# A change to a kernel

A Trainium2 kernel in raw Bass. Each change is traced through the code before it is run; then its result is given, and at the end why.

## The inputs

The reference program's inputs, by name, type and shape:

~~~text
x: float32 [6250, 256]
src: int32 [100000]
dst: int32 [100000]
edge_attr_128: float32 [100000, 128]
L0_gnn_W_edge: float32 [128, 256]
L0_gnn_b_edge: float32 [256]
L0_gnn_W1: float32 [256, 256]
L0_gnn_b1: float32 [256]
L0_gnn_W2: float32 [256, 256]
L0_gnn_b2: float32 [256]
L0_gnn_eps: float32 []
L0_gnn_gamma: float32 [256]
L0_gnn_beta: float32 [256]
L0_mix_Wqkv: float32 [768, 256]
L0_mix_ln1_g: float32 [256]
L0_mix_ln1_b: float32 [256]
L0_mix_W1: float32 [256, 256]
L0_mix_b1: float32 [256]
L0_mix_W2: float32 [256, 256]
L0_mix_b2: float32 [256]
L0_mix_ln2_g: float32 [256]
L0_mix_ln2_b: float32 [256]
L0_ffn_W_gat: float32 [256, 16]
L0_ffn_att_src: float32 [4, 4]
L0_ffn_att_dst: float32 [4, 4]
L0_ffn_b_gat: float32 [16]
L0_ffn_ln_gamma: float32 [16]
L0_ffn_ln_beta: float32 [16]
L0_ffn_W1: float32 [4, 256, 512]
L0_ffn_b1: float32 [4, 512]
L0_ffn_W2: float32 [4, 512, 256]
L0_ffn_b2: float32 [4, 256]
L0_ffn_edge_index: int32 [2, 131072]
~~~

## The kernel

This version passes the check below. Parts that the changes do not touch are left out, as marked.

~~~python
import numpy as np
import concourse.bass as bass
from concourse import mybir
from contextlib import ExitStack
F32 = mybir.dt.float32
BF16 = mybir.dt.bfloat16
I32 = mybir.dt.int32
ALU = mybir.AluOpType
ACT = mybir.ActivationFunctionType
AX = mybir.AxisListType.X
P = 128
N_NODES = 6250
C = 256
KC = C // P
# ... lines 15 to 17 left out
NT = -(-N_NODES // P)
NPAD = NT * P
ST = 7
STEPS = NT // ST
SN = ST * P
HN = SN // 2
LN_EPS = 1e-5
HD = 32
HH = P // HD
EXPERTS = 4
HEADS = 4
GF = HEADS * EXPERTS
FF = 512
FC = FF // P
ROW = GF + HEADS
BIG = 1.0e30
class Chain:
    def __init__(self, eng, sem, base=0):
        self.eng, self.sem, self.base, self.n = eng, sem, base, 0
    def add(self, ins):
        self.n += 1
        ins.then_inc(self.sem, 1)
    def wait(self):
        self.eng.wait_ge(self.sem, self.base + self.n)
    def __call__(self, ins):
        self.add(ins)
        self.wait()
class Program:
    def __init__(self, nc, args, stack):
        self.nc, self.a, self.stack = nc, args, stack
        self.turns = stack.enter_context(nc.semaphore("turns"))
        self.sems = []
    def sem(self, name):
        self.sems.append(self.nc.alloc_semaphore(name=name))
        return self.sems[-1]
# ... lines 53 to 58 left out
    def keep(self, name, shape, dtype=F32):
        return self.stack.enter_context(self.nc.sbuf_tensor(name, shape, dtype))
def node_rows(ap, i):
    return ap[bass.ds(i * SN, SN), :].rearrange("(j p) c -> p j c", p=P)
def feat_cols(ap, i):
    return ap[:, :, bass.ds(i * SN, SN)].rearrange("h p n -> p h n")
def setup(pg):
    nc, a = pg.nc, pg.a
    pg.ident = pg.keep("ident", [P, P])
    pg.ones_row = pg.keep("ones_row", [1, P])
    pg.zeros = pg.keep("zeros", [P, 512])
    pg.headmask = pg.keep("headmask", [P, HH])
    pg.valid = pg.keep("valid", [P, NT])
    pg.kv_blocks = pg.keep("kv_blocks", [P, KC, P + HH])
    pg.first = pg.keep("first", [P, NT], I32)
    pg.last = pg.keep("last", [P, NT], I32)
    pg.starts = pg.keep("starts", [P, NT, 8])
    pg.sums = pg.keep("sums", [P, NT, ROW])
    pg.gate = pg.keep("gate", [P, NT, EXPERTS])
    pg.xpad = pg.dram("xpad", [NPAD, C]).ap()
    pg.xn_d = pg.dram("xn_d", [NPAD, C]).ap()
    pg.xb_d = pg.dram("xb_d", [NPAD, C]).ap()
    pg.xT_d = pg.dram("xT_d", [KC, P, NPAD]).ap()
    pg.mix_d = pg.dram("mix_d", [NPAD, C]).ap()
    pg.x2_d = pg.dram("x2_d", [NPAD, C]).ap()
    pg.x3T_d = pg.dram("x3T_d", [KC, P, NPAD]).ap()
# ... lines 85 to 110 left out
def norm_statistics(nc, dve, ch, turns, rows, stats, mv, var, var_ready, std, std_ready, count):
    for j in range(ST):
        ch.add(nc.vector.bn_stats(out=stats[:, j, :], in_=rows[:, j, :]))
    ch.wait()
    dve.sem_inc(turns, 1)
    for j in range(ST):
        ch.add(nc.vector.bn_aggr(out=mv[:, j, :], in_=stats[:, j, :]))
    ch.wait()
    nc.vector.tensor_scalar_add(var[:, :], mv[:, :, 1], LN_EPS).then_inc(var_ready, 1)
    dve.wait_ge(std_ready, count)
    ch(nc.vector.reciprocal(var[:, :], std[:, :]))
NORM_STEPS = 2 * ST + 1
def normalise(nc, ch, out, rows, mv, rstd):
    for j in range(ST):
        ch.add(nc.vector.tensor_scalar(out=out[:, j, :], in0=rows[:, j, :], scalar1=mv[:, j, 0:1],
                                       scalar2=rstd[:, j:j + 1], op0=ALU.subtract, op1=ALU.mult))
    ch.wait()
UNITS = [(q, min(4, KC * ST - q)) for q in range(0, KC * ST, 4)]
NU = len(UNITS)
# ... lines 130 to 137 left out
def copy_blocks(nc, act, out, tp, tp_ready, tp_free, out_ready, count):
    flat = out[:, :, :].rearrange("p h n -> p (h n)")
    for u, (q0, nq) in enumerate(UNITS):
        act.wait_ge(tp_ready, count + u + 1)
        nc.scalar.activation(flat[:, q0 * P:(q0 + nq) * P], tp[u % 2][:, 0:nq * P], ACT.Copy).then_inc(tp_free, 1)
    act.wait_ge(tp_free, count + NU + 2)
    act.sem_inc(out_ready, 1)
def stage_norm(pg):
    nc, a = pg.nc, pg.a
    with ExitStack() as st:
        sb = lambda n, s, d=F32: st.enter_context(nc.sbuf_tensor("n_" + n, s, d))
        pb = lambda n, s, d=F32: st.enter_context(nc.psum_tensor("n_" + n, s, d))
        x_in, xn, xb = sb("x_in", [P, ST, C]), sb("xn", [P, ST, C]), sb("xb", [P, ST, C])
        xT = sb("xT", [P, KC, SN])
        b_edge = sb("b_edge", [P, C])
        wkv = sb("wkv", [P, KC, 2 * C])
        stats, mv = sb("stats", [P, ST, 6]), sb("mv", [P, ST, 2])
        std, rstd = sb("std", [P, ST]), sb("rstd", [P, ST])
        kneg, kexp, kf = (sb(n, [P, ST, C]) for n in ("kneg", "kexp", "kf"))
        vf = sb("vf", [P, ST, KC, P + 1])
        tp = [pb(f"tp{i}", [P, 512]) for i in range(2)]
# ... lines 159 to 162 left out
        w_ready, steps = pg.sem("n_w_ready"), pg.sem("n_steps")
        var_ready, std_ready = pg.sem("n_var_ready"), pg.sem("n_std_ready")
        xn_ready, xn_free = pg.sem("n_xn_ready"), pg.sem("n_xn_free")
        stored = pg.sem("n_stored")
        tp_ready, tp_free = pg.sem("n_tp_ready"), pg.sem("n_tp_free")
        xT_ready, xT_free, xT_stored = pg.sem("n_xT_ready"), pg.sem("n_xT_free"), pg.sem("n_xT_stored")
# ... lines 169 to 172 left out
        with nc.Block() as block:
# ... lines 174 to 194 left out
            def _(dve):
                dve.sem_inc(rows_free, 1)
                dve.wait_ge(w_ready, 32)
                K = NORM_STEPS + ST
# ... lines 199 to 283 left out
def scatter_batches(pg, pool, name, first, count, ready=None):
# ... lines 285 to 307 left out
def stage_sort(pg):
    nc, a = pg.nc, pg.a
    pg.sorted_d = pg.dram("sorted_d", [P * RUN, 1], I32).ap()
    lo_d = pg.dram("lo_d", [G_EDGES], BF16).ap()
    with ExitStack() as st:
        sb = lambda n, s, d=F32: st.enter_context(nc.sbuf_tensor("s_" + n, s, d))
        pb = lambda n, s, d=F32: st.enter_context(nc.psum_tensor("s_" + n, s, d))
# ... lines 315 to 322 left out
        before = sb("before", [P, P])
# ... lines 324 to 335 left out
        tp = [pb(f"tp{i}", [P, 512]) for i in range(2)]
# ... lines 337 to 339 left out
        loaded, steps, const = pg.sem("s_loaded"), pg.sem("s_steps"), pg.sem("s_const")
        keys_ready, src_ready = pg.sem("s_keys_ready"), pg.sem("s_src_ready")
        lo_stored = pg.sem("s_lo_stored")
        tp_ready, tp_free, cols_ready = pg.sem("s_tp_ready"), pg.sem("s_tp_free"), pg.sem("s_cols_ready")
# ... lines 344 to 354 left out
        with nc.Block() as block:
# ... lines 356 to 385 left out
            def _(dve):
# ... lines 387 to 428 left out
                def prepare(ch, n, b, turn):
                    dve.wait_ge(sets_used, n + 1)
                    one_hots(b, n * GB)
                    dve.wait_ge(row_ready[b], turn * 16 + 16)
# ... lines 433 to 438 left out
                    nc.vector.tensor_tensor(out=same[b][:, :, :], in0=same[b][:, :, :],
                                            in1=before_b[:, :].unsqueeze(1).to_broadcast([P, GB, P]),
                                            op=ALU.mult).then_inc(sets_ready, 1)
# ... lines 442 to 447 left out
                K = 4
# ... lines 449 to 462 left out
            def _(act):
                act.sem_inc(tp_free, 2)
                n = 0
                for dst in (src_col, lo_col, hi_col):
                    for b in range(GR):
                        act.wait_ge(tp_ready, n + 1)
                        nc.scalar.activation(dst[:, :].rearrange("p (r b) -> p b r", b=GR)[:, b, :], tp[n % 2][:, 0:P],
                                             ACT.Copy).then_inc(tp_free, 1)
                        n += 1
                act.wait_ge(tp_free, n + 2)
# ... lines 473 to 478 left out
            def _(pe):
# ... lines 480 to 483 left out
                for src in (src_f, lo_f, hi_f):
                    for b in range(GR):
                        pe.wait_ge(tp_free, n + 1)
                        nc.tensor.transpose(tp[n % 2][:, 0:P], src[:, b * P:(b + 1) * P], pg.ident[:, :]).then_inc(tp_ready, 1)
# ... lines 488 to 517 left out
EB = 8
# ... lines 519 to 529 left out
def stage_edges(pg):
    nc, a = pg.nc, pg.a
    with ExitStack() as st:
        sb = lambda n, s, d=F32: st.enter_context(nc.sbuf_tensor("e_" + n, s, d))
        pb = lambda n, s, d=F32: st.enter_context(nc.psum_tensor("e_" + n, s, d))
# ... lines 535 to 549 left out
        tp = [pb(f"tp{h}", [P, EB // 2, P]) for h in range(2)]
        pre = [pb(f"pre{q}", [P, 2, C]) for q in range(EQ)]
        part = [pb(f"part{b}", [P, 2, KC, WIN]) for b in range(2)]
        idx_init, idx_loaded, w_ready = pg.sem("e_idx_init"), pg.sem("e_idx_loaded"), pg.sem("e_w_ready")
        steps, src_ready, dst_fixed = pg.sem("e_steps"), pg.sem("e_src_ready"), pg.sem("e_dst_fixed")
# ... lines 555 to 560 left out
        tp_ready, eaT_ready, pre_ready = pg.sem("e_tp_ready"), pg.sem("e_eaT_ready"), pg.sem("e_pre_ready")
# ... lines 562 to 564 left out
        with nc.Block() as block:
            @block.sync
            def _(sp):
                sp.dma_start(w_edge[:, :], a["w_edge"]).then_inc(w_ready, 16)
# ... lines 569 to 573 left out
                def load(i, b, tail):
                    sp.wait_ge(tp_ready, (i * 2 + b) * 2 + 2)
                    if tail:
                        rows = a["edge_attr"][E_FULL * P * EB:N_EDGES, :].rearrange("(p t) d -> p t d", t=EB)
                        sp.dma_start(ea[b][0:E_TAIL, :, :], rows).then_inc(ea_ready[b], 16)
                    else:
                        rows = a["edge_attr"][bass.ds((i * 2 + b) * (P * EB), P * EB), :].rearrange("(p t) d -> p t d", t=EB)
                        sp.dma_start(ea[b][:, :, :], rows).then_inc(ea_ready[b], 16)
# ... lines 582 to 587 left out
            def _(pool):
# ... lines 589 to 597 left out
                with pool.Fori(0, EG // 2) as i:
# ... lines 599 to 609 left out
            def _(act):
                act.sem_inc(eaT_ready, 2)
                def copy_attributes(g, b):
                    for h in range(2):
                        act.wait_ge(tp_ready, g * 2 + h + 5)
                        nc.scalar.activation(eaT[b][:, h * EQ:(h + 1) * EQ, :], tp[h][:, :, :], ACT.Copy).then_inc(eaT_ready, 1)
# ... lines 616 to 622 left out
                with act.Fori(0, EG // 2 - 1) as i:
# ... lines 624 to 629 left out
            def _(dve):
                ch = Chain(dve, steps)
# ... lines 632 to 654 left out
                ch(nc.vector.tensor_tensor_scan(out=more_sum[:, :], data0=pg.ones_row[:, 0:EG], data1=more[:, :], initial=0.0,
                                                op0=ALU.mult, op1=ALU.add))
# ... lines 657 to 663 left out
                def one_hot(out, g, node):
                    return nc.vector.tensor_tensor(
                        out=out[:, :, :], in0=nodes[:, bass.ds(node, WIN)].unsqueeze(1).to_broadcast([P, EB, WIN]),
                        in1=dst_f[:, bass.ds(g, 1), :].rearrange("p o t -> p (o t)").unsqueeze(2).to_broadcast([P, EB, WIN]),
# ... lines 668 to 671 left out
                def messages(g, b, turn):
                    dve.wait_ge(gathered[b], turn * (16 * EB) + 16 * EB)
# ... lines 674 to 683 left out
                def finish_group(g, b, next_messages=None):
# ... lines 685 to 694 left out
                    dve.sem_inc(pg.turns, 1)
                    with dve.If(further > 0):
                        with dve.Fori(0, further) as j:
                            dve.wait_ge(summedx, before + j + 1)
                            dve.sem_inc(pg.turns, 1)
# ... lines 700 to 706 left out
                with dve.Fori(0, EG // 2 - 1) as i:
# ... lines 708 to 715 left out
            def _(pe):
                pe.sem_inc(tp_ready, 4)
# ... lines 718 to 726 left out
                pe.wait_ge(w_ready, 16)
                def turn_attributes(i, b):
                    g = i * 2 + b
                    pe.wait_ge(ea_ready[b], i * 16 + 16)
                    for h in range(2):
                        pe.wait_ge(eaT_ready, g * 2 + h + 1)
                        for t in range(EQ):
                            last = nc.tensor.transpose(tp[h][:, t, :], ea[b][:, h * EQ + t, :], pg.ident[:, :])
                        last.then_inc(tp_ready, 1)
# ... lines 736 to 746 left out
                def sum_group(g, b):
# ... lines 748 to 758 left out
                    with pe.If(further > 0):
                        with pe.Fori(0, further) as j:
# ... lines 761 to 767 left out
                turn_attributes(0, 1)
                project(0, 0)
                with pe.Fori(0, EG // 2 - 1) as i:
                    for b in range(2):
                        project(i * 2 + (b + 1), 1 - b)
                        sum_group(i * 2 + b, b)
                        turn_attributes(i + 1, b)
                project(EG - 1, 1)
                sum_group(EG - 2, 0)
                sum_group(EG - 1, 1)
def row_of(ap, n):
    return ap.rearrange("(o c) -> o c", o=1).to_broadcast([P, n])
def col_of(ap):
# ... lines 781 to 796 stand in the diff
        sb = lambda n, s, d=F32: st.enter_context(nc.sbuf_tensor("m_" + n, s, d))
        pb = lambda n, s, d=F32: st.enter_context(nc.psum_tensor("m_" + n, s, d))
        wq, w1, w2 = (sb(n, [P, KC, C]) for n in ("wq", "w1", "w2"))
        b1 = sb("b1", [P, KC])
        b2, g1, be1, g2, be2 = (sb(n, [P, C]) for n in ("b2", "g1", "be1", "g2", "be2"))
# ... lines 802 to 807 stand in the diff
        fm = [pb(f"fm{i}", [P, HN]) for i in range(2)]
# ... lines 809 to 817 stand in the diff
        tp_ready, tp_free, x1T_ready = pg.sem("m_tp_ready"), pg.sem("m_tp_free"), pg.sem("m_x1T_ready")
        hT_ready, yp_ready, yp_free = pg.sem("m_hT_ready"), pg.sem("m_yp_ready"), pg.sem("m_yp_free")
        out_ready, out_stored, out_free = pg.sem("m_out_ready"), pg.sem("m_out_stored"), pg.sem("m_out_free")
        with nc.Block() as block:
            @block.sync
            def _(sp):
                sp.dma_start(wq[:, :, :], weights_of(a["mix_wqkvT"][:, 0:C])).then_inc(w_ready, 16)
                sp.dma_start(w1[:, :, :], weights_of(a["mix_w1T"])).then_inc(w_ready, 16)
                sp.dma_start(w2[:, :, :], weights_of(a["mix_w2T"])).then_inc(w_ready, 16)
                with nc.allow_non_contiguous_dma(reason="two vectors of 256"):
# ... lines 828 to 871 stand in the diff
                        for c in range(KC):
# ... lines 873 to 956 stand in the diff
    with ExitStack() as st:
        sb = lambda n, s, d=F32: st.enter_context(nc.sbuf_tensor("g_" + n, s, d))
        pb = lambda n, s, d=F32: st.enter_context(nc.psum_tensor("g_" + n, s, d))
        h2T = sb("h2T", [P, KC, NPAD])
        w1, w2 = sb("w1", [P, KC, C]), sb("w2", [P, KC, C])
        b1, b2, gamma, beta = (sb(n, [P, KC]) for n in ("b1", "b2", "gamma", "beta"))
        gain = sb("gain", [P, 1])
        scale, shift = sb("scale", [P, KC]), sb("shift", [P, KC])
        bstats, bmv, bvar, bstd = sb("bstats", [P, KC, 2 * STEPS, 6]), sb("bmv", [P, KC, 2]), sb("bvar", [P, KC]), sb("bstd", [P, KC])
        h0T = sb("h0T", [P, KC, SN])
        xT, hT = sb("xT", [P, KC, SN]), sb("hT", [P, KC, SN])
        fm = [pb(f"fm{i}", [P, HN]) for i in range(2)]
        tp = [pb(f"tp{i}", [P, 512]) for i in range(2)]
        tb = [pb(f"tb{i}", [P, 512]) for i in range(2)]
        gp = pb("gp", [P, ST, GF])
        w_ready, loaded, xT_free = pg.sem("g_w_ready"), pg.sem("g_loaded"), pg.sem("g_xT_free")
        steps, h0_ready, h0_used = pg.sem("g_steps"), pg.sem("g_h0_ready"), pg.sem("g_h0_used")
        bvar_ready = pg.sem("g_bvar_ready")
        fm_ready, fm_free, hT_ready, h2_ready = pg.sem("g_fm_ready"), pg.sem("g_fm_free"), pg.sem("g_hT_ready"), pg.sem("g_h2_ready")
        loops_out = pg.sem("g_loops_out")
        with nc.Block() as block:
# ... lines 978 to 984 left out
            def _(sp):
                sp.dma_start(w1[:, :, :], weights_of(a["gnn_w1"])).then_inc(w_ready, 16)
                sp.dma_start(w2[:, :, :], weights_of(a["gnn_w2"])).then_inc(w_ready, 16)
                with nc.allow_non_contiguous_dma(reason="vectors of 256"):
                    for d, v in ((b1, "gnn_b1"), (b2, "gnn_b2"), (gamma, "gnn_gamma"), (beta, "gnn_beta")):
                        sp.dma_start(d[:, :], col_of(a[v])).then_inc(w_ready, 16)
                sp.dma_start(gain[:, :], a["gnn_eps"].to_broadcast([P, 1])).then_inc(w_ready, 16)
                with sp.Fori(0, STEPS) as i:
                    sp.wait_ge(xT_free, i + 1)
                    sp.dma_start(xT[:, :, :], feat_cols(pg.xT_d, i)).then_inc(loaded, 16)
            @block.vector
            def _(dve):
                dve.sem_inc(xT_free, 1)
                dve.wait_ge(w_ready, 7 * 16)
                ch = Chain(dve, steps)
                ch(nc.vector.tensor_scalar_add(gain[:, :], gain[:, :], 1.0))
                with dve.Fori(0, STEPS) as i:
                    dve.wait_ge(loaded, i * 16 + 16)
                    dve.wait_ge(h0_used, i + 1)
                    nc.vector.scalar_tensor_tensor(out=h0T[:, :, :], in0=xT[:, :, :], scalar=gain[:, 0:1],
                                                   in1=pg.agg[:, :, bass.ds(i * SN, SN)], op0=ALU.mult, op1=ALU.add
                                                   ).then_inc(h0_ready, 1)
                    dve.wait_ge(h0_ready, i + 1)
                    dve.sem_inc(xT_free, 1)
                dve.wait_ge(h2_ready, 4 * STEPS)
                for m in range(KC):
                    for k in range(2 * STEPS):
                        ch.add(nc.vector.bn_stats(out=bstats[:, m, k, :], in_=h2T[:, m, k * HN:min((k + 1) * HN, N_NODES)]))
# ... lines 1013 to 1018 left out
                dve.wait_ge(h2_ready, 4 * STEPS + 1)
                ch(nc.vector.reciprocal(bvar[:, :], bstd[:, :]))
                ch(nc.vector.tensor_tensor(out=scale[:, :], in0=bvar[:, :], in1=gamma[:, :], op=ALU.mult))
                ch(nc.vector.tensor_tensor(out=shift[:, :], in0=bmv[:, :, 0], in1=scale[:, :], op=ALU.mult))
                ch(nc.vector.tensor_tensor(out=shift[:, :], in0=beta[:, :], in1=shift[:, :], op=ALU.subtract))
            @block.scalar
            def _(act):
                act.sem_inc(fm_free, 2)
                act.wait_ge(w_ready, 7 * 16)
                with act.Fori(0, STEPS) as i:
                    for n in range(4):
                        m, h = n // 2, n % 2
                        act.wait_ge(fm_ready, i * 8 + n + 1)
                        nc.scalar.activation(hT[:, m, h * HN:(h + 1) * HN], fm[n % 2][:, :], ACT.Relu,
                                             bias=b1[:, m:m + 1]).then_inc(fm_free, 1)
                    act.wait_ge(fm_free, i * 8 + 6)
                    act.sem_inc(hT_ready, 1)
                    for n in range(4):
                        m, h = n // 2, n % 2
                        act.wait_ge(fm_ready, i * 8 + n + 5)
                        nc.scalar.activation(h2T[:, m, bass.ds(i * SN + h * HN, HN)], fm[n % 2][:, :], ACT.Identity,
                                             bias=b2[:, m:m + 1]).then_inc(fm_free, 1)
                    act.wait_ge(fm_free, i * 8 + 10)
                    act.sem_inc(h2_ready, 4)
                act.wait_ge(bvar_ready, 1)
                nc.scalar.activation(bstd[:, :], bvar[:, :], ACT.Sqrt).then_inc(h2_ready, 1)
            @block.tensor
            def _(pe):
                pe.sem_inc(h0_used, 1)
# ... lines 1048 to 1057 stand in the diff
        wg = sb("wg", [P, KC, GF])
        att_s, att_d = sb("att_s", [P, GF]), sb("att_d", [P, GF])
        trow, prod = sb("trow", [P, ST, ROW]), sb("prod", [P, ST, GF])
        w3_ready, in_ready, x_in_free = pg.sem("j_w_ready"), pg.sem("j_in_ready"), pg.sem("j_x_in_free")
        jsteps, rT_ready, rT_used = pg.sem("j_steps"), pg.sem("j_rT_ready"), pg.sem("j_rT_used")
        bp_ready, bp_free = pg.sem("j_bp_ready"), pg.sem("j_bp_free")
        var_ready, std_ready, x2_ready, x3_ready = pg.sem("j_var_ready"), pg.sem("j_std_ready"), pg.sem("j_x2_ready"), pg.sem("j_x3_ready")
        out_free, stored = pg.sem("j_out_free"), pg.sem("j_stored")
        tq_ready, tq_free, x3T_ready = pg.sem("j_tq_ready"), pg.sem("j_tq_free"), pg.sem("j_x3T_ready")
        gp_ready, trow_ready = pg.sem("j_gp_ready"), pg.sem("j_trow_ready")
        with nc.Block() as block:
            @block.sync
            def _(sp):
                sp.dma_start(wg[:, :, :], weights_of(a["w_gat"])).then_inc(w3_ready, 16)
                sp.dma_start(att_s[:, :], row_of(a["att_src"].rearrange("h e -> (h e)"), GF)).then_inc(w3_ready, 16)
                sp.dma_start(att_d[:, :], row_of(a["att_dst"].rearrange("h e -> (h e)"), GF)).then_inc(w3_ready, 16)
                with sp.Fori(0, STEPS) as i:
                    sp.wait_ge(x_in_free, i + 1)
                    sp.dma_start(x_in[:, :, :], node_rows(pg.xpad, i)).then_inc(in_ready, 16)
                    sp.dma_start(mix[:, :, :], node_rows(pg.mix_d, i)).then_inc(in_ready, 16)
            @block.gpsimd
            def _(pool):
                pool.sem_inc(out_free, 1)
                with pool.Fori(0, STEPS) as i:
                    pool.wait_ge(x2_ready, i + 1)
                    pool.dma_start(node_rows(pg.x2_d, i), x2[:, :, :]).then_inc(stored, 16)
                    pool.wait_ge(x3T_ready, i + 1)
                    pool.dma_start(feat_cols(pg.x3T_d, i), x3T[:, :, :]).then_inc(stored, 16)
                    pool.wait_ge(trow_ready, i + 1)
                    pool.dma_start(node_rows(pg.table_d, i), trow[:, :, :]).then_inc(stored, 16)
                    pool.wait_ge(stored, i * 48 + 48)
                    pool.sem_inc(out_free, 1)
            @block.scalar
            def _(act):
                act.sem_inc(tq_free, 2)
                act.sem_inc(bp_free, 2)
                with act.Fori(0, STEPS) as i:
# ... lines 1095 to 1098 left out
                    act.wait_ge(var_ready, i + 1)
                    nc.scalar.activation(std[:, :], rstd[:, :], ACT.Sqrt).then_inc(std_ready, 1)
                    act.wait_ge(out_free, i + 1)
                    copy_blocks(nc, act, x3T, tp, tq_ready, tq_free, x3T_ready, i * NU)
            @block.tensor
            def _(pe):
                pe.sem_inc(rT_used, 1)
                pe.wait_ge(w3_ready, 48)
                with pe.Fori(0, STEPS) as i:
                    pe.wait_ge(rT_ready, i * 2 + 2)
                    for u, (q0, nq) in enumerate(UNITS):
                        pe.wait_ge(bp_free, i * NU + u + 1)
# ... lines 1111 to 1117 left out
                    transpose_rows(nc, pe, x3, pg.ident, tp, tq_ready, tq_free, i * NU)
                    pe.wait_ge(x3T_ready, i + 1)
                    pe.wait_ge(out_free, i + 1)
# ... lines 1121 to 1126 left out
            def _(dve):
                dve.sem_inc(x_in_free, 1)
                dve.wait_ge(w3_ready, 48)
                ch = Chain(dve, jsteps)
                ch(nc.vector.memset(pg.starts[:, :, :], 0.0))
                ch(nc.vector.memset(pg.starts[:, :, 0:1], 1.0))
                K = NU + 1 + NORM_STEPS + ST + 4
                with dve.Fori(0, STEPS) as i:
                    ch = Chain(dve, jsteps, i * K + 2)
                    dve.wait_ge(in_ready, i * 32 + 32)
                    dve.wait_ge(out_free, i + 1)
                    x2f = x2[:, :, :].rearrange("p j c -> p (j c)")
                    xf = x_in[:, :, :].rearrange("p j c -> p (j c)")
                    for u, (q0, nq) in enumerate(UNITS):
                        dve.wait_ge(bp_ready, i * NU + u + 1)
# ... lines 1142 to 1147 left out
                    norm_statistics(nc, dve, ch, pg.turns, x2, stats, mv, rstd, var_ready, std, std_ready, i + 1)
                    normalise(nc, ch, x3, x2, mv, rstd)
# ... lines 1150 to 1152 left out
                    for att, out in ((att_s, trow[:, :, GF:ROW]), (att_d, pg.starts[:, bass.ds(i * ST, ST), 1:1 + HEADS])):
                        if att is att_d:
                            ch.wait()
                        ch(nc.vector.tensor_tensor(out=prod[:, :, :], in0=trow[:, :, 0:GF],
                                                   in1=att[:, :].unsqueeze(1).to_broadcast([P, ST, GF]), op=ALU.mult))
                        red = nc.vector.tensor_reduce(out=out, in_=prod[:, :, :].rearrange("p j (h e) -> p j h e", h=HEADS),
                                                      axis=AX, op=ALU.add)
                        if att is att_s:
# ... lines 1161 to 1164 left out
                    assert ch.n == K, ch.n
GC = 29
assert RUN % GC == 0 and (RUN // GC) % 2 == 1
def stage_attend(pg):
# ... lines 1169 to 1171 left out
    with ExitStack() as st:
        sb = lambda n, s, d=F32: st.enter_context(nc.sbuf_tensor("a_" + n, s, d))
        pb = lambda n, s, d=F32: st.enter_context(nc.psum_tensor("a_" + n, s, d))
# ... lines 1175 to 1179 left out
        zeroed, scattered, loaded = pg.sem("a_zeroed"), pg.sem("a_scattered"), pg.sem("a_loaded")
# ... lines 1181 to 1184 left out
        with nc.Block() as block:
            @block.sync
            def _(sp):
                sp.dma_start(order[:, :], pg.sorted_d.rearrange("(p c) o -> p (c o)", p=P)).then_inc(loaded, 16)
                z = pg.zeros[:, 0:296].unsqueeze(1).to_broadcast([P, 29, 296])
# ... lines 1190 to 1193 left out
                with sp.Fori(0, NG // 2) as i:
# ... lines 1195 to 1200 left out
            def _(pool):
# ... lines 1202 to 1205 left out
                pool.wait_ge(loaded, 16)
                def gather(i, b, first=False):
# ... lines 1208 to 1212 left out
                    pool.sem_inc(pg.turns, 1)
# ... lines 1214 to 1219 left out
                with pool.Fori(1, NG // 2) as i:
# ... lines 1221 to 1234 left out
        tp = pb("tp", [P, 2, P])
        cp = pb("cp", [P, ROW])
        steps, give_ready, giveT_ready = pg.sem("a_steps"), pg.sem("a_give_ready"), pg.sem("a_giveT_ready")
# ... lines 1238 to 1242 left out
        with nc.Block() as block:
            @block.tensor
            def _(pe):
                for n, w in enumerate(CARRIES):
                    pe.wait_ge(give_ready, n + 1)
                    for m in range(2):
                        last = nc.tensor.transpose(tp[0:w, m, :], give[:, m, 0:w], pg.ident[:, :])
# ... lines 1250 to 1345 left out
def stage_gate(pg):
    nc, a = pg.nc, pg.a
    with ExitStack() as st:
        sb = lambda n, s, d=F32: st.enter_context(nc.sbuf_tensor("t_" + n, s, d))
        bias, gain, shift = (sb(n, [P, GF]) for n in ("bias", "gain", "shift"))
        den, agg, sq = sb("den", [P, NT, HEADS]), sb("agg", [P, NT, GF]), sb("sq", [P, NT, GF])
        mean, var, std = sb("mean", [P, NT]), sb("var", [P, NT]), sb("std", [P, NT])
        score, ahead, cmp = sb("score", [P, NT, EXPERTS]), sb("ahead", [P, NT, EXPERTS]), sb("cmp", [P, NT])
        most, total = sb("most", [P, NT]), sb("total", [P, NT])
        loaded, steps = pg.sem("t_loaded"), pg.sem("t_steps")
        var_ready, std_ready, exp_in, exp_out = pg.sem("t_var_ready"), pg.sem("t_std_ready"), pg.sem("t_exp_in"), pg.sem("t_exp_out")
        with nc.Block() as block:
            @block.sync
            def _(sp):
                for d, v in ((bias, "b_gat"), (gain, "ln_gamma"), (shift, "ln_beta")):
                    sp.dma_start(d[:, :], row_of(a[v], GF)).then_inc(loaded, 16)
                sp.wait_ge(loaded, 48)
            @block.scalar
            def _(act):
                act.wait_ge(var_ready, 1)
                nc.scalar.activation(std[:, :], var[:, :], ACT.Sqrt).then_inc(std_ready, 1)
# ... lines 1367 to 1369 left out
            def _(dve):
# ... lines 1371 to 1374 left out
                dve.wait_ge(loaded, 48)
# ... lines 1376 to 1387 left out
                dve.sem_inc(var_ready, 1)
                dve.wait_ge(std_ready, 1)
# ... lines 1390 to 1411 left out
def experts(pg, block, st):
    nc, a = pg.nc, pg.a
    pg.y_d = pg.dram("y_d", [EXPERTS, NPAD, C]).ap()
    sb = lambda n, s, d=F32: st.enter_context(nc.sbuf_tensor("x_" + n, s, d))
    pb = lambda n, s, d=F32: st.enter_context(nc.psum_tensor("x_" + n, s, d))
    w1, w2 = sb("w1", [P, EXPERTS, KC, FF]), sb("w2", [P, EXPERTS, FC, C])
    b1, b2 = sb("b1", [P, EXPERTS, FC]), sb("b2", [P, EXPERTS, C])
    xT = sb("xT", [P, KC, SN])
    hT = [sb(f"hT{b}", [P, FC, SN]) for b in range(2)]
    y = [sb(f"y{b}", [P, ST, C]) for b in range(2)]
    hp = [pb(f"hp{i}", [P, HN]) for i in range(4)]
    yp = [pb(f"yp{i}", [P, C]) for i in range(4)]
    w_ready, xT_ready = pg.sem("x_w_ready"), pg.sem("x_xT_ready")
# ... lines 1425 to 1430 left out
    def _(act):
        for e in range(EXPERTS):
            act.dma_start(w1[:, e, :, :], weights_of(a["ffn_w1"][e])).then_inc(w_ready, 16)
# ... lines 1434 to 1441 left out
        def store(i, e):
            k = i * EXPERTS + e
            act.wait_ge(y_ready, k + 1)
            act.dma_start(node_rows(pg.y_d[e], i), y[e % 2][:, :, :]).then_inc(y_stored[e % 2], 16)
# ... lines 1446 to 1455 left out
        def step(i, first, last):
            for e in range(EXPERTS):
                hidden(i, e)
                if e == EXPERTS - 1 and not last:
                    act.dma_start(xT[:, :, :], feat_cols(pg.x3T_d, i + 1)).then_inc(xT_ready, 16)
                if e > 0 or not first:
                    p = (e - 1) % EXPERTS
                    k = i * EXPERTS + e - 1
                    act.wait_ge(y_ready, k + 1)
                    act.dma_start(node_rows(pg.y_d[p], i if e else i - 1), y[p % 2][:, :, :]).then_inc(y_stored[p % 2], 16)
                    act.wait_ge(y_stored[p % 2], ((k // 2) if first else i * (EXPERTS // 2) + (e - 1) // 2) * 16 + 16)
                    act.sem_inc(y_free, 1)
# ... lines 1468 to 1474 left out
    def _(pe):
# ... lines 1476 to 1496 left out
        def step(i, first):
            pe.wait_ge(xT_ready, i * 16 + 16)
            for e in range(EXPERTS):
                up(i, e)
                if e > 0:
                    down(i, e - 1)
            down(i, EXPERTS - 1)
# ... lines 1504 to 1519 left out
def stage_combine(pg, out):
    nc, a = pg.nc, pg.a
    with ExitStack() as st:
        sb = lambda n, s, d=F32: st.enter_context(nc.sbuf_tensor("c_" + n, s, d))
# ... lines 1524 to 1529 left out
        with nc.Block() as block:
# ... lines 1531 to 1553 left out
            def _(act):
# ... lines 1555 to 1559 left out
                rest = N_NODES - (NT - 1) * P
# ... lines 1561 to 1566 left out
        pg = Program(nc, args, stack)
# ... lines 1568 to 1617 left out
~~~

## The check

Each version is built for the chip and then run in the instruction-level simulator with its race detector on. The run must end, and the outputs must be finite and agree with the reference within bounds. A version can fail by a data race, a semaphore race, a deadlock, NaN or inf, wrong values, a read of memory that it has not written, or a refusal by the build. The simulator fills memory that was never written with NaN and refuses most reads of bytes that still belong to an earlier tile.

## Change 1, to the kernel above

~~~diff
--- before.py
+++ after.py
@@ -781,16 +781,12 @@
     return ap.rearrange("(h p) -> p h", p=P)
 def weights_of(ap):
     return ap.rearrange("(h p) n -> p h n", p=P)
-def feature_major(nc, pe, out, wT, xT, out_ready, out_free, ready, free):
-    n = 0
-    for m in range(KC):
-        for h in range(2):
-            pe.wait_ge(out_free, free + n + 1)
-            for c in range(KC):
-                last = nc.tensor.matmul(out[n % 2][:, :], wT[:, c, m * P:(m + 1) * P], xT[:, c, h * HN:(h + 1) * HN],
-                                        start=(c == 0), stop=(c == KC - 1))
-            last.then_inc(out_ready, 1)
-            n += 1
+def feature_block(nc, out, wT, xT, n):
+    m, h = n // 2, n % 2
+    for c in range(KC):
+        last = nc.tensor.matmul(out[h][:, :], wT[:, c, m * P:(m + 1) * P], xT[:, c, h * HN:(h + 1) * HN],
+                                start=(c == 0), stop=(c == KC - 1))
+    return last
 def stage_mix(pg):
     nc, a = pg.nc, pg.a
     with ExitStack() as st:
@@ -802,6 +798,7 @@
         xT, xn = sb("xT", [P, KC, SN]), sb("xn", [P, ST, C])
         qneg, qexp, qT = (sb(n, [P, KC, SN]) for n in ("qneg", "qexp", "qT"))
         den, z = sb("den", [P, KC, HH]), sb("z", [P, KC, HH])
+        rest = sb("rest", [P, ST, C])
         t, x1, x1T, hT, y = sb("t", [P, ST, C]), sb("x1", [P, ST, C]), sb("x1T", [P, KC, SN]), sb("hT", [P, KC, SN]), sb("y", [P, ST, C])
         out = sb("out", [P, ST, C])
         stats, mv, std, rstd = sb("stats", [P, ST, 6]), sb("mv", [P, ST, 2]), sb("std", [P, ST]), sb("rstd", [P, ST])
@@ -809,9 +806,9 @@
         att = [pb(f"att{i}", [P, KC, P + HH]) for i in range(2)]
         tp = [pb(f"tp{i}", [P, 512]) for i in range(2)]
         yp = [pb(f"yp{i}", [P, C]) for i in range(2)]
-        w_ready, loaded, in_free = pg.sem("m_w_ready"), pg.sem("m_loaded"), pg.sem("m_in_free")
-        xn_free, xT_free = pg.sem("m_xn_free"), pg.sem("m_xT_free")
-        steps, fm_ready, fm_free = pg.sem("m_steps"), pg.sem("m_fm_ready"), pg.sem("m_fm_free")
+        w_ready, xT_loaded, xn_loaded = pg.sem("m_w_ready"), pg.sem("m_xT_loaded"), pg.sem("m_xn_loaded")
+        steps, fm_ready = pg.sem("m_steps"), pg.sem("m_fm_ready")
+        fm_free = [pg.sem(f"m_fm_free{b}") for b in range(2)]
         qneg_ready, qexp_ready = pg.sem("m_qneg_ready"), pg.sem("m_qexp_ready")
         qT_ready, att_ready, att_free = pg.sem("m_qT_ready"), pg.sem("m_att_ready"), pg.sem("m_att_free")
         var_ready, std_ready, x1_ready = pg.sem("m_var_ready"), pg.sem("m_std_ready"), pg.sem("m_x1_ready")
@@ -828,44 +825,44 @@
                     sp.dma_start(b1[:, :], col_of(a["mix_b1"])).then_inc(w_ready, 16)
                 for d, v in ((b2, "mix_b2"), (g1, "mix_g1"), (be1, "mix_be1"), (g2, "mix_g2"), (be2, "mix_be2")):
                     sp.dma_start(d[:, :], row_of(a[v], C)).then_inc(w_ready, 16)
-                def load(i):
-                    sp.wait_ge(xT_free, i + 1)
-                    sp.dma_start(xT[:, :, :], feat_cols(pg.xT_d, i)).then_inc(loaded, 16)
-                    sp.wait_ge(xn_free, i + 1)
-                    sp.dma_start(xn[:, :, :], node_rows(pg.xn_d, i)).then_inc(loaded, 16)
-                def store(i):
+                sp.sem_inc(out_free, 1)
+                with sp.Fori(0, STEPS) as i:
                     sp.wait_ge(out_ready, i + 1)
                     sp.dma_start(node_rows(pg.mix_d, i), out[:, :, :]).then_inc(out_stored, 16)
                     sp.wait_ge(out_stored, i * 16 + 16)
                     sp.sem_inc(out_free, 1)
-                sp.sem_inc(out_free, 1)
-                load(0)
-                with sp.Fori(0, STEPS - 1) as i:
-                    load(i + 1)
-                    store(i)
-                store(STEPS - 1)
             @block.gpsimd
             def _(pool):
                 scatter_batches(pg, pool, "m", SORT_BATCHES, MIX_BATCHES)
+            LAST = STEPS - 1
+            q_base = lambda i, start: 0 if start else i * 8 - 4
+            hidden_base = lambda i, end: i * 8 + (4 if end else 8)
+            norm1_count = lambda i, start: 1 if start else i * 2
+            norm2_count = lambda i, end: i * 2 + (2 if end else 3)
             @block.tensor
             def _(pe):
-                pe.sem_inc(xT_free, 1)
                 pe.wait_ge(w_ready, 9 * 16)
-                with pe.Fori(0, STEPS) as i:
-                    pe.wait_ge(loaded, i * 32 + 32)
-                    feature_major(nc, pe, fm, wq, xT, fm_ready, fm_free, i * 8, i * 8)
+                def queries(i, start=False):
+                    pe.wait_ge(xT_loaded, i * 16 + 16)
+                    for n in range(4):
+                        pe.wait_ge(fm_free[n % 2], q_base(i, start) // 2 + (n // 2 + 1))
+                        feature_block(nc, fm, wq, xT, n).then_inc(fm_ready, 1)
+                def attention(i):
                     pe.wait_ge(qT_ready, i * 4 + 4)
-                    pe.sem_inc(xT_free, 1)
                     for j in range(ST):
                         pe.wait_ge(att_free, i * ST + j + 1)
                         for h in range(KC):
                             last = nc.tensor.matmul(att[j % 2][:, h, :], qT[:, h, j * P:(j + 1) * P], pg.kv_blocks[:, h, :],
                                                     start=True, stop=True)
                         last.then_inc(att_ready, 1)
+                def turn(i):
                     pe.wait_ge(x1_ready, i + 1)
                     transpose_rows(nc, pe, x1, pg.ident, tp, tp_ready, tp_free, i * NU)
+                def hidden_and_out(i, end=False):
                     pe.wait_ge(x1T_ready, i + 1)
-                    feature_major(nc, pe, fm, w1, x1T, fm_ready, fm_free, i * 8 + 4, i * 8 + 4)
+                    for n in range(4):
+                        pe.wait_ge(fm_free[n % 2], hidden_base(i, end) // 2 + (n // 2 + 1))
+                        feature_block(nc, fm, w1, x1T, n).then_inc(fm_ready, 1)
                     pe.wait_ge(hT_ready, i * 4 + 4)
                     for j in range(ST):
                         pe.wait_ge(yp_free, i * ST + j + 1)
@@ -873,84 +870,134 @@
                             last = nc.tensor.matmul(yp[j % 2][:, :], hT[:, c, j * P:(j + 1) * P], w2[:, c, :],
                                                     start=(c == 0), stop=(c == KC - 1))
                         last.then_inc(yp_ready, 1)
+                queries(0, True)
+                attention(0)
+                with pe.Fori(0, LAST) as i:
+                    turn(i)
+                    queries(i + 1)
+                    hidden_and_out(i)
+                    attention(i + 1)
+                turn(LAST)
+                hidden_and_out(LAST, True)
             @block.scalar
             def _(act):
                 act.sem_inc(tp_free, 2)
-                act.wait_ge(w_ready, 9 * 16)
-                with act.Fori(0, STEPS) as i:
+                def load_xT(i):
+                    act.dma_start(xT[:, :, :], feat_cols(pg.xT_d, i)).then_inc(xT_loaded, 16)
+                def load_xn(i):
+                    act.dma_start(xn[:, :, :], node_rows(pg.xn_d, i)).then_inc(xn_loaded, 16)
+                def exponents(i, load_next):
                     for n in range(4):
                         m, h = n // 2, n % 2
                         act.wait_ge(qneg_ready, i * 4 + n + 1)
                         nc.scalar.activation(qexp[:, m, h * HN:(h + 1) * HN], qneg[:, m, h * HN:(h + 1) * HN],
                                              ACT.Exp).then_inc(qexp_ready, 1)
-                    act.wait_ge(var_ready, i * 2 + 1)
+                    if load_next:
+                        load_xT(i + 1)
+                def root(count):
+                    act.wait_ge(var_ready, count)
                     nc.scalar.activation(std[:, :], rstd[:, :], ACT.Sqrt).then_inc(std_ready, 1)
-                    copy_blocks(nc, act, x1T, tp, tp_ready, tp_free, x1T_ready, i * NU)
+                def gelu(i, end=False):
                     for n in range(4):
                         m, h = n // 2, n % 2
-                        act.wait_ge(fm_ready, i * 8 + 4 + n + 1)
+                        act.wait_ge(fm_ready, hidden_base(i, end) + n + 1)
                         nc.scalar.activation(hT[:, m, h * HN:(h + 1) * HN], fm[n % 2][:, :], ACT.Gelu,
                                              bias=b1[:, m:m + 1]).then_inc(hT_ready, 1)
                         act.wait_ge(hT_ready, i * 4 + n + 1)
-                        act.sem_inc(fm_free, 1)
-                    act.wait_ge(var_ready, i * 2 + 2)
-                    nc.scalar.activation(std[:, :], rstd[:, :], ACT.Sqrt).then_inc(std_ready, 1)
+                        act.sem_inc(fm_free[n % 2], 1)
+                def step(i, load_next):
+                    copy_blocks(nc, act, x1T, tp, tp_ready, tp_free, x1T_ready, i * NU)
+                    exponents(i + 1, load_next)
+                    gelu(i)
+                    root(norm1_count(i + 1, False))
+                    if load_next:
+                        load_xn(i + 2)
+                    root(norm2_count(i, False))
+                load_xT(0)
+                load_xn(0)
+                act.wait_ge(w_ready, 9 * 16)
+                exponents(0, True)
+                root(norm1_count(0, True))
+                load_xn(1)
+                with act.Fori(0, LAST - 1) as i:
+                    step(i, True)
+                step(LAST - 1, False)
+                copy_blocks(nc, act, x1T, tp, tp_ready, tp_free, x1T_ready, LAST * NU)
+                gelu(LAST, True)
+                root(norm2_count(LAST, True))
             @block.vector
             def _(dve):
-                dve.sem_inc(xn_free, 1)
-                dve.sem_inc(fm_free, 2)
+                for bank in fm_free:
+                    dve.sem_inc(bank, 1)
                 dve.sem_inc(att_free, 2)
                 dve.sem_inc(yp_free, 2)
                 dve.wait_ge(w_ready, 9 * 16)
-                K = 4 * ST + 2 * (NORM_STEPS + ST + 1) + 2 + ST
                 def affine(ch, rows, gain, shift):
                     ch(nc.vector.tensor_tensor(out=rows[:, :, :], in0=rows[:, :, :],
                                                in1=gain[:, :].unsqueeze(1).to_broadcast([P, ST, C]), op=ALU.mult))
                     return nc.vector.tensor_tensor(out=rows[:, :, :], in0=rows[:, :, :],
                                                    in1=shift[:, :].unsqueeze(1).to_broadcast([P, ST, C]), op=ALU.add)
-                with dve.Fori(0, STEPS) as i:
-                    ch = Chain(dve, steps, i * K)
+                def queries(i, start=False):
                     for n in range(4):
                         m, h = n // 2, n % 2
-                        dve.wait_ge(fm_ready, i * 8 + n + 1)
+                        dve.wait_ge(fm_ready, q_base(i, start) + n + 1)
                         nc.vector.tensor_scalar_min(qneg[:, m, h * HN:(h + 1) * HN], fm[n % 2][:, :], 0.0).then_inc(qneg_ready, 1)
                         dve.wait_ge(qexp_ready, i * 4 + n + 1)
                         nc.vector.scalar_tensor_tensor(out=qT[:, m, h * HN:(h + 1) * HN], in0=fm[n % 2][:, :], scalar=0.0,
                                                        in1=qexp[:, m, h * HN:(h + 1) * HN], op0=ALU.max, op1=ALU.add
                                                        ).then_inc(qT_ready, 1)
                         dve.wait_ge(qT_ready, i * 4 + n + 1)
-                        dve.sem_inc(fm_free, 1)
+                        dve.sem_inc(fm_free[n % 2], 1)
+                def attention_and_norm(ch, i, start=False):
                     for j in range(ST):
                         dve.wait_ge(att_ready, i * ST + j + 1)
                         ch(nc.vector.tensor_scalar_add(den[:, :, :], att[j % 2][:, :, P:P + HH], 1e-6))
                         ch(nc.vector.reciprocal(z[:, :, :], den[:, :, :]))
                         for h in range(KC):
-                            nc.vector.tensor_tensor(out=t[:, j, h * P:(h + 1) * P].rearrange("p (g d) -> p g d", g=HH),
-                                                    in0=att[j % 2][:, h, 0:P].rearrange("p (g d) -> p g d", g=HH),
-                                                    in1=z[:, h, :].unsqueeze(2).to_broadcast([P, HH, HD]),
-                                                    op=ALU.mult).then_inc(steps, 1)
-                            ch.n += 1
+                            ch.add(nc.vector.tensor_tensor(out=t[:, j, h * P:(h + 1) * P].rearrange("p (g d) -> p g d", g=HH),
+                                                           in0=att[j % 2][:, h, 0:P].rearrange("p (g d) -> p g d", g=HH),
+                                                           in1=z[:, h, :].unsqueeze(2).to_broadcast([P, HH, HD]), op=ALU.mult))
                         ch.wait()
                         dve.sem_inc(att_free, 1)
-                    dve.wait_ge(loaded, i * 32 + 32)
+                    dve.wait_ge(xn_loaded, i * 16 + 16)
                     ch(nc.vector.tensor_tensor(out=t[:, :, :], in0=t[:, :, :], in1=xn[:, :, :], op=ALU.add))
-                    dve.sem_inc(xn_free, 1)
-                    norm_statistics(nc, dve, ch, pg.turns, t, stats, mv, rstd, var_ready, std, std_ready, i * 2 + 1)
+                    norm_statistics(nc, dve, ch, pg.turns, t, stats, mv, rstd, var_ready, std, std_ready, norm1_count(i, start))
+                    if not start:
+                        dve.wait_ge(x1T_ready, i)
                     normalise(nc, ch, x1, t, mv, rstd)
                     affine(ch, x1, g1, be1).then_inc(x1_ready, 1)
                     dve.wait_ge(x1_ready, i + 1)
-                    ch(nc.vector.tensor_tensor(out=t[:, :, :], in0=x1[:, :, :],
+                def add_bias(ch):
+                    ch(nc.vector.tensor_tensor(out=rest[:, :, :], in0=x1[:, :, :],
                                                in1=b2[:, :].unsqueeze(1).to_broadcast([P, ST, C]), op=ALU.add))
+                def outputs(ch, i):
                     for j in range(ST):
                         dve.wait_ge(yp_ready, i * ST + j + 1)
-                        ch(nc.vector.tensor_tensor(out=y[:, j, :], in0=t[:, j, :], in1=yp[j % 2][:, :], op=ALU.add))
+                        ch(nc.vector.tensor_tensor(out=y[:, j, :], in0=rest[:, j, :], in1=yp[j % 2][:, :], op=ALU.add))
                         dve.sem_inc(yp_free, 1)
-                    norm_statistics(nc, dve, ch, pg.turns, y, stats, mv, rstd, var_ready, std, std_ready, i * 2 + 2)
+                def second_norm(ch, i, end=False):
+                    norm_statistics(nc, dve, ch, pg.turns, y, stats, mv, rstd, var_ready, std, std_ready, norm2_count(i, end))
                     dve.wait_ge(out_free, i + 1)
                     normalise(nc, ch, out, y, mv, rstd)
                     affine(ch, out, g2, be2).then_inc(out_ready, 1)
                     dve.wait_ge(out_ready, i + 1)
-                    assert ch.n == K
+                ch = Chain(dve, steps)
+                queries(0, True)
+                attention_and_norm(ch, 0, True)
+                K0 = ch.n
+                K = K0 + ST + NORM_STEPS + ST + 2
+                with dve.Fori(0, LAST) as i:
+                    ch = Chain(dve, steps, i * K + K0)
+                    add_bias(ch)
+                    queries(i + 1)
+                    outputs(ch, i)
+                    attention_and_norm(ch, i + 1)
+                    second_norm(ch, i)
+                    assert ch.n == K, (ch.n, K)
+                ch = Chain(dve, steps, K0 + LAST * K)
+                add_bias(ch)
+                outputs(ch, LAST)
+                second_norm(ch, LAST, True)
 def stage_gnn(pg):
     nc, a = pg.nc, pg.a
     pg.table_d = pg.dram("table_d", [NPAD, ROW]).ap()
@@ -1048,10 +1095,14 @@
                 pe.wait_ge(w_ready, 7 * 16)
                 with pe.Fori(0, STEPS) as i:
                     pe.wait_ge(h0_ready, i + 1)
-                    feature_major(nc, pe, fm, w1, h0T, fm_ready, fm_free, i * 8, i * 8)
+                    for n in range(4):
+                        pe.wait_ge(fm_free, i * 8 + n + 1)
+                        feature_block(nc, fm, w1, h0T, n).then_inc(fm_ready, 1)
                     pe.wait_ge(hT_ready, i + 1)
                     pe.sem_inc(h0_used, 1)
-                    feature_major(nc, pe, fm, w2, hT, fm_ready, fm_free, i * 8 + 4, i * 8 + 4)
+                    for n in range(4):
+                        pe.wait_ge(fm_free, i * 8 + n + 5)
+                        feature_block(nc, fm, w2, hT, n).then_inc(fm_ready, 1)
         x_in, mix, x2 = sb("x_in", [P, ST, C]), sb("mix", [P, ST, C]), sb("x2", [P, ST, C])
         x3, x3T, rT = sb("x3", [P, ST, C]), xT, hT
         stats, mv, std, rstd = sb("stats", [P, ST, 6]), sb("mv", [P, ST, 2]), sb("std", [P, ST]), sb("rstd", [P, ST])
~~~

### Trace

1. Hunks in order.
- `feature_major` goes. `feature_block(nc, out, wT, xT, n)` issues KC matmuls into `out[h]` and returns the last.
- `stage_mix` buffers: adds `rest` [P, 7, 256] fp32.
- Semaphores: `loaded`, `in_free`, `xn_free`, `xT_free` go; `xT_loaded`, `xn_loaded` and a per-bank list `fm_free` come.
- sync keeps the weight loads and, per step, only the stores. Helpers `LAST`, `q_base`, `hidden_base`, `norm1_count`, `norm2_count` appear.
- PE, scalar and vector are software pipelined; the per-step loads move to scalar.
- `stage_gnn`: both `feature_major` calls are expanded.

2. Sizes: NT=49, ST=7, STEPS=7, LAST=6, SN=896, HN=448, KC=2, NORM_STEPS=15. In `feature_block`, h=n%2, so `out[h]` is the former `out[n % 2]`, with the same m and h. The gnn waits become `i*8+n+1` and `i*8+n+5`, equal to the old `free+n+1` with bases 0 and 4. Values are identical there. No printed line still calls `feature_major`; left-out lines cannot be judged.

3. Space. `rest` costs 7*256*4 = 7168 B. The mix stage's own tensors come to about 6144+5120+14336+21504+35840+7168+7168, roughly 97 KB. The gnn stage holds about 106 KB (h2T 50176, three 7168 tiles, four more 7168 tiles, weights). What `scatter_batches` adds to mix is left out, but growth is small. The PSUM tensors are unchanged.

4. Issue orders.
- PE: Q(0), A(0); trip i: T(i), Q(i+1), H(i) with its outputs, A(i+1); then T(6), H(6).
- DVE: Q(0), AN(0); trip i: bias(i), Q(i+1), outputs(i), AN(i+1), norm2(i); then bias(6), outputs(6), norm2(6).
- ACT: exp(0), root; step i: copy(i), exp(i+1), gelu(i), root, load xn, root; then copy(6), gelu(6), root.

Is there a cycle? T(i) needs `x1_ready` i+1 from AN(i), and ACT's copy(i) frees `tp`. Q(i+1) on PE, DVE and ACT follows T and copy. gelu(i) meets H(i). DVE outputs(i) needs H(i), which needs copy(i) and the banks freed by Q(i+1), both earlier. A(i+1) meets AN(i+1), then the roots follow in DVE's order. No cycle appears, also at the tail.

5. `fm_ready` counts. Q(0) gives 1..4 (base 0). Trip 0: Q(1) base 1*8-4=4, values 5..8; H(0) base 8, values 9..12. Trip 3: Q(4) base 28, H(3) base 32. After trip 5 the count is 4+48=52; `hidden_base(6, True)`=48+4=52. All match.

6. `fm_free[b]` is incremented by both DVE and ACT. Can different increments meet one wait? Each bank starts at 1. Q(0) n=0 waits for 1, n=2 for 2. Q(1) n=0 waits for 4//2+1=3, i.e. two frees. H(0) n=0 waits for 8//2+1=5, i.e. four frees. H(6) waits for 52//2+1=27, i.e. 26 frees: 2+24. Each matmul pair waits for every earlier free of its bank, so only one use per bank is outstanding and the increments are totally ordered. A shared counter would have mixed DVE and ACT here; the split prevents that. It also keeps PE, DVE and ACT off one bank together, since DVE frees after `qT_ready` and ACT after `hT_ready`.

7. `//` is applied to an expression of a loop variable, for example `q_base(i, start) // 2`. The value is always even and nonnegative. Whether the builder's expressions take `//` is not shown by any printed line (experts' `k // 2` runs only with integers), and the Trainium skill does not say. This stays a residual risk, not a finding.

8. ST is odd, so bank 0 is used at j=6 and again at the next j=0. `att_free` for A(i+1), j=0 asks 7(i+1)+1 with 2 initial, which leaves j=6 of A(i) possibly unfreed. Is it ordered otherwise? A(i+1) first waits `qT_ready` (i+1)*4+4, and DVE does Q(i+1) after AN(i), whose every attention block ended in `ch.wait()`. Ordered. For `yp`, H(i+1) waits `x1T_ready` i+2, hence `x1_ready` i+2, which DVE signals after outputs(i). Also ordered.

9. `x1` is rewritten in AN(i+1) while T(i) may read it. `dve.wait_ge(x1T_ready, i)` with argument i+1 needs copy(i) done, which needs all of T(i). The bias read of `x1` was waited on by the chain. `x1T`: copy(i+1) comes after gelu(i) saw all four hidden blocks, so PE finished reading. The same gelu precedes copy(6).

10. `qT` is rewritten in Q(i+1) after AN(i) waited all seven `att_ready`, so PE's reads are over. `qneg` was read before `qexp_ready`; `qexp` is rewritten only after a new `qneg_ready`, issued after the previous `qT_ready` wait. `hT` in gelu(i) comes after root norm2(i-1), which follows outputs(i-1) and all their `yp_ready`.

11. `t`, `y`, `rest`. `t` no longer carries the bias sum; outputs read `rest`. `y` from outputs(i) survives AN(i+1), which touches only `t`, `x1`, `stats`, `mv`, `rstd`, `den` and `z`. Norm2(i) recomputes the statistics from `y`, so sharing is harmless.

12. Loads. xT(0) starts; exp(0) loads xT(1); step i in 0..4 loads xT(i+2), up to 6; step(5, False) loads none. The load follows the wait `qneg_ready` i*4+4, reached only after `fm_ready` of block 3, so PE has read `xT`. xn(1) goes after `var_ready` 1, which DVE raises after the chained add of `xn`; step i loads xn(i+2) after norm1(i+1), up to 6. The DMA page warns of two transfers sharing one semaphore; here the next one is issued only after the previous count of 16 was consumed, so one is in flight. HWDGE from ACT with plain fp32 copies is allowed.

13. Roots: norm1(0)=1; trip i gives 2i+2 then 2i+3; trip 5 gives 12, 13; the last is 14. ACT's sequence is the same. `std` is rewritten only after DVE's chained reciprocal, since the next `var_ready` follows it. DVE still gives `turns` 14 increments.

14. Chain. AN: 28+1+15+7+1=52=K0. Trip: 1+7+52+15+7+1=83; K=52+7+15+7+2=83, so the assertion holds. Bases `i*K+K0` and `K0+6*K` continue the count.

15. Stores: `out_free` starts at 1, and norm2(i) waits i+1; sync waits each store fully. Sound.

16. Weighing: no ordering, count or data fault was found. The riskiest new access is the overwrite of `x1` during the overlapped norm, closed by `dve.wait_ge(x1T_ready, i)`. The remaining doubt is `//` on loop expressions and unseen lines. The forecast is a pass.

Verdict before the run: it passes the check (chance of passing: 88 in 100).

### Result

The version passed the check.

## Why change 1 passed

A near version failed with a semaphore race:

~~~text
SemaphoreRace: Activation (I-3195) increments semaphore 106:m_fm_free from 10 to 11 and is not ordered after PE (I-2968)'s wait for it >= 10, which can be met by DVE (I-3480) (incremented it to 10) and also by this update: on hardware the wait may pass after either.
~~~

From that version to this one (the hunks that bear on the fault; 2 others are left out):

~~~diff
--- before.py
+++ after.py
@@ -812,5 +808,6 @@
         yp = [pb(f"yp{i}", [P, C]) for i in range(2)]
         w_ready, xT_loaded, xn_loaded = pg.sem("m_w_ready"), pg.sem("m_xT_loaded"), pg.sem("m_xn_loaded")
-        steps, fm_ready, fm_free = pg.sem("m_steps"), pg.sem("m_fm_ready"), pg.sem("m_fm_free")
+        steps, fm_ready = pg.sem("m_steps"), pg.sem("m_fm_ready")
+        fm_free = [pg.sem(f"m_fm_free{b}") for b in range(2)]
         qneg_ready, qexp_ready = pg.sem("m_qneg_ready"), pg.sem("m_qexp_ready")
         qT_ready, att_ready, att_free = pg.sem("m_qT_ready"), pg.sem("m_att_ready"), pg.sem("m_att_free")
@@ -848,5 +845,7 @@
                 def queries(i, start=False):
                     pe.wait_ge(xT_loaded, i * 16 + 16)
-                    feature_major(nc, pe, fm, wq, xT, fm_ready, fm_free, q_base(i, start), q_base(i, start))
+                    for n in range(4):
+                        pe.wait_ge(fm_free[n % 2], q_base(i, start) // 2 + (n // 2 + 1))
+                        feature_block(nc, fm, wq, xT, n).then_inc(fm_ready, 1)
                 def attention(i):
                     pe.wait_ge(qT_ready, i * 4 + 4)
@@ -862,5 +861,7 @@
                 def hidden_and_out(i, end=False):
                     pe.wait_ge(x1T_ready, i + 1)
-                    feature_major(nc, pe, fm, w1, x1T, fm_ready, fm_free, hidden_base(i, end), hidden_base(i, end))
+                    for n in range(4):
+                        pe.wait_ge(fm_free[n % 2], hidden_base(i, end) // 2 + (n // 2 + 1))
+                        feature_block(nc, fm, w1, x1T, n).then_inc(fm_ready, 1)
                     pe.wait_ge(hT_ready, i * 4 + 4)
                     for j in range(ST):
@@ -904,5 +905,5 @@
                                              bias=b1[:, m:m + 1]).then_inc(hT_ready, 1)
                         act.wait_ge(hT_ready, i * 4 + n + 1)
-                        act.sem_inc(fm_free, 1)
+                        act.sem_inc(fm_free[n % 2], 1)
                 def step(i, load_next):
                     copy_blocks(nc, act, x1T, tp, tp_ready, tp_free, x1T_ready, i * NU)
@@ -927,5 +928,6 @@
             @block.vector
             def _(dve):
-                dve.sem_inc(fm_free, 2)
+                for bank in fm_free:
+                    dve.sem_inc(bank, 1)
                 dve.sem_inc(att_free, 2)
                 dve.sem_inc(yp_free, 2)
@@ -946,5 +948,5 @@
                                                        ).then_inc(qT_ready, 1)
                         dve.wait_ge(qT_ready, i * 4 + n + 1)
-                        dve.sem_inc(fm_free, 1)
+                        dve.sem_inc(fm_free[n % 2], 1)
                 def attention_and_norm(ch, i, start=False):
                     for j in range(ST):
~~~

The riskiest place is the hand-over of the `fm` banks from queries to hidden blocks. Pipelining puts `hidden_and_out(i)`, whose blocks Activation frees, right behind `queries(i + 1)`, whose blocks DVE frees.

In the near version one `m_fm_free` started at 2, and DVE took it to 6 in `queries(0)` and toward 10 in `queries(1)`. PE's second hidden block waited for 10. Its first block needed only 9, so Activation's `gelu` could free that block while DVE still read bank 1 for its last query. Either increment could be the tenth, as the message says; the block and the bank are recounted from the code. On hardware PE could likely overwrite bank 1 early (not run).

Here `fm_free[n % 2]` counts per bank. The second hidden block waits for `fm_free[1]` to reach 5: 1 at the start, then two frees each from `queries(0)` and `queries(1)`. Activation can raise that bank only after PE passes this wait.

The old kernel shared one counter safely. `x1T_ready` put hidden blocks behind DVE's query frees. DVE's next queries came after the second norm, whose `std_ready` followed Activation's frees. The message shows a case of the rule: no wait may be meetable by a different increment that is ordered neither after the wait nor after the increments that it counts.

The trace in hindsight. The forecast was right, and for the right cause. Step 6 decided it: it saw that a shared counter would mix DVE and Activation, and recounted the per-bank waits 3, 5 and 27 correctly. It did not work out which wait fails in the shared form; the message shows it is the one for 10. The pass settles the doubt of step 7, `//` on loop expressions, for the builder. Steps 3 and 16 left unseen lines open; the pass shows that nothing in them failed this check.

To carry over. When software pipelining moves two engines' uses of alternating buffers next to each other, check for each wait on a shared free counter whether the other engine can supply the count early; one counter per buffer, with each use waiting for all earlier frees of it, orders them.
